# A change to a kernel

A Trainium2 kernel in raw Bass. Each change is traced through the code before it is run; then its result is given, and at the end why.

## The inputs

From the reference program:

~~~python
kernel_name = 'mk_sandwich_d1_jaxref_r2_9a5a61'
~~~

The reference program's inputs, by name, type and shape:

~~~text
L0_attn_x: float32 [2, 4096, 512]
L0_attn_w_qkv: float32 [1536, 512]
L0_attn_w_proj: float32 [512, 512]
L0_attn_b_proj: float32 [512]
L0_ffn_Wq: float32 [512, 512]
L0_ffn_Wk: float32 [512, 512]
L0_ffn_Wv: float32 [512, 512]
L0_ffn_Wqa: float32 [512, 64]
L0_ffn_Wqb: float32 [64, 512]
L0_ffn_Wka: float32 [512, 64]
L0_ffn_Wkb: float32 [64, 512]
L0_ffn_Wg1a: float32 [512, 16]
L0_ffn_Wg1b: float32 [16, 512]
L0_ffn_bg1: float32 [512]
L0_ffn_Wg2a: float32 [512, 16]
L0_ffn_Wg2b: float32 [16, 512]
L0_ffn_bg2: float32 [512]
L0_ffn_We: float32 [512, 4]
L0_ffn_Wga: float32 [512, 64]
L0_ffn_Wgb: float32 [64, 512]
L0_ffn_norm_w: float32 [64]
L0_ffn_Wo: float32 [512, 512]
~~~

## The kernel

This version passes the check below. Parts that the changes do not touch are left out, as marked.

~~~python
import concourse.bass as bass
from concourse import mybir
from contextlib import ExitStack
BATCH, SEQ, C = 2, 4096, 512
P = 128
KT = C // P
TILES = SEQ // P
GT = 4
GROUPS = TILES // GT
H1, D1 = 16, 32
H2, D2 = 8, 64
PAIRS = H2 // 2
NEXP = 4
REGION = 13060
PATHS = 1 + NEXP
LORA, GLR = 64, 16
# ... lines 17 to 21 left out
W_SCALE = 64.0
QZ_SCALE = 64.0
TINY = 1e-30
LS_SCALE = 16.0
# ... lines 26 to 37 left out
L_COLS = 2 * P + NEXP
def sandwich_kernel(nc, x_d, wqkv_d, wproj_d, bproj_d, wb_d, wl_d, ws_d, wo_d, nw_d, consts_d, out_d):
    f32, f16 = mybir.dt.float32, mybir.dt.float16
    ALU = mybir.AluOpType
    ACT = mybir.ActivationFunctionType
    X = mybir.AxisListType.X
# ... lines 44 to 49 left out
    with ExitStack() as ctx:
        def sb(name, *shape, dt=f32):
            return ctx.enter_context(nc.sbuf_tensor(name, [P, *shape], dt))
        wqk = sb("wqk", 2, KT, 2 * C, dt=f16)
        bproj = sb("bproj", C)
        wb = sb("wb", 2, KT, 3 * C, dt=f16)
        wl = sb("wl", 2, KT, L_COLS, dt=f16)
        ws = sb("ws", 2, 5, C, dt=f16)
        wo = sb("wo", 2, KT, C, dt=f16)
# ... lines 59 to 66 left out
        ident, causal, centred, halves = const("ident"), const("causal"), const("centred"), const("halves")
        blocks, score, one_rows = const("blocks"), const("score"), const("one_rows")
        mix = sb("mix", 2, KT, C, dt=f16)
        bias16 = sb("bias16", C, dt=f16)
        rk, ksum_q = sb("rk", KT), sb("ksum_q", KT)
        kden = sb("kden", KT, P)
        region = sb("region", REGION)
        region2 = sb("region2", REGION2)
        cursor = [0, 0]
        def cut(*shape, own=0, dt=f32):
            n = 1
            for k in shape:
                n *= k
            words = n // 2 if dt == f16 else n
            a = (region, region2)[own][:, cursor[own]:cursor[own] + words]
            cursor[own] += words
            if dt == f16:
                a = a.bitcast(f16)
            if len(shape) == 1:
                return a
            names = "abcd"[:len(shape)]
            return a.rearrange(f"p ({' '.join(names)}) -> p {' '.join(names)}", **dict(zip(names, shape)))
# ... lines 89 to 94 left out
        cursor[0] = 0
        moment = cut(KT, C)
        ctxT = cut(KT, P)
        cursor[0] = 2 * GT * C
        w_in = cut(KT, 2 * C)
        cursor[0] = 2 * GT * C
        mix_f = cut(KT, C)
        cursor[0] = 0
        qz, xn = cut(C), cut(2, C, dt=f16)
        xnT, qz16 = cut(2, KT, P, dt=f16), cut(2, KT, P, dt=f16)
# ... lines 105 to 107 left out
        ls16 = gch[:, 0:2 * C].bitcast(f16).rearrange("p (x a b) -> p x a b", x=2, a=2)
        v, vm = cut(2, C), cut(NEXP, C)
        ep1, em1, ep2, em2 = cut(C), cut(C), cut(C), cut(C)
        q1g, k1g, q2g, k2g = ep1, em1, ep2, em2
# ... lines 112 to 123 stand in the diff
        x4 = cut(GT, C, own=1)
        kacc = cut(2, C, own=1)
        assert cursor[1] <= REGION2, cursor
        cursor[1] = 0
# ... lines 128 to 130 left out
        cursor[1] = 0
# ... lines 132 to 134 left out
        decay = sb("decay", PAIRS, PATHS)
        exs = sb("exs", 2, PAIRS, PATHS, 2)
        og, og16, ogT = sb("og", C), sb("og16", 2, C, dt=f16), sb("ogT", 2, KT, P, dt=f16)
        osq = junk = og
# ... lines 139 to 145 stand in the diff
        xmean, wsum = sb("xmean", 1), sb("wsum", KT)
        lnv = sb("lnv", 3, 1)
        rstd = sb("rstd", 3, 1)
        lnv1, rstd1 = sb("lnv1", 1), sb("rstd1", 1)
# ... lines 150 to 156 stand in the diff
        bank = [psum[:, i, :] for i in range(8)]
        bank16 = [x.bitcast(f16) for x in bank]
        sems = {}
        def S(name):
            if name not in sems:
                sems[name] = ctx.enter_context(nc.semaphore(name))
            return sems[name]
        CREDITS = {
            "scalar": ["xT4_full", "kh_ok", "q_read", "xh_ok",
                       "xnT_ok", "low1_ok", "labi_ok", "lexp_ok", "abs_ok", "ex_ok", "ln_ok", "sig_ok",
# ... lines 167 to 178 stand in the diff
                S(name)
        def cur(n):
            return n + 2
        def prev(n):
            return n + 1
# ... lines 184 to 237 left out
        def _(pe):
            mm = nc.tensor.matmul
# ... lines 240 to 242 left out
            def mm3(out, lhs, rhs, start, stop):
# ... lines 244 to 261 stand in the diff
                if again:
# ... lines 263 to 268 left out
            def low_rank(n):
                pe.wait_ge(S("xnT_ok"), cur(n))
                for part in range(2):
                    for g in range(KT):
                        last = mm3(bank[7][:, part * P:(part + 1) * P], lambda x: wl[:, x, g, part * P:(part + 1) * P],
                            lambda x: xnT[:, x, g, :], g == 0, g == KT - 1)
                last.then_inc(S("low_pe"), 1)
# ... lines 276 to 288 stand in the diff
                mm(out, low[:, which, :], ws[:, 0, k, :], start=True, stop=False)
                return mm(out, low[:, which, :], ws[:, 1, k, :], start=False, stop=True)
            def gates(n):
                pe.wait_ge(S("low_ok"), cur(n))
                pe.wait_ge(S("am1_ok"), prev(n))
                pe.wait_ge(S("am2_ok"), prev(n))
                for k, which in ((0, 1), (1, 1), (2, 0)):
                    last = second(bank[4 + k], which, k)
                last.then_inc(S("g_pe"), 1)
            def wide(n, where, w0, done):
                for g in range(KT):
                    last = mm3(bank[where], lambda x: xnT[:, x, g, :], lambda x: wb[:, x, g, w0:w0 + C], g == 0, g == KT - 1)
                last.then_inc(S(done), 1)
# ... lines 302 to 329 stand in the diff
                    f = slice(pr * P, (pr + 1) * P)
                    for x in range(2):
                        mm(bank[1][:, pr * 10:pr * 10 + 2], ls16[:, x, 0, f], halves16[:, :], start=(x == 0), stop=(x == 1))
                    for x in range(2):
                        last = mm(bank[1][:, pr * 10 + 2:pr * 10 + 10], ls16[:, x, 1, f],
                                  hm[:, :, :].rearrange("p e h -> p (e h)"), start=(x == 0), stop=(x == 1))
# ... lines 336 to 348 stand in the diff
                    for odd in range(2):
                        h = slice(odd * D2, odd * D2 + D2)
                        last = mm(bank[where[odd]][:, pr * P:(pr + 1) * P], kT[h, pr, :], qT[h, pr, :], start=True, stop=True)
                last.then_inc(S("a_pe"), 1)
            def state_products(n, p, ahead):
                pe.wait_ge(S("vm_ok"), cur(n))
# ... lines 355 to 360 left out
                pe.wait_ge(S("e2_ok"), cur(n))
                if ahead:
                    pe.wait_ge(S("x1_ok"), cur(n + 1))
# ... lines 364 to 388 stand in the diff
                pe.wait_ge(S("og_ok"), cur(n))
# ... lines 390 to 399 left out
            def step(n, p, front=True, back=True, ahead=True):
                m, mp = n - 1, 1 - p
                if front:
                    low_rank(n)
# ... lines 404 to 425 stand in the diff
                    half_sums(n)
                if ahead:
# ... lines 428 to 436 left out
            with batches(pe) as b:
# ... lines 438 to 499 left out
                for g in range(KT):
# ... lines 501 to 507 stand in the diff
                step(n0, 0, back=False)
# ... lines 509 to 514 left out
        def _(act):
# ... lines 516 to 524 left out
            def rstd_of(n, k, src, eps):
                ac(junk[:, :], src, ACT.Square, accum_out=ss[:, k, :]).then_inc(S(f"ss{k}_ok"), 1)
                act.wait_ge(S(f"ss{k}_ok"), n + 1)
                ac(lnv[:, k, :], ss[:, k, :], ACT.Ln, bias=eps[:, :], scale=1.0 / C).then_inc(S(f"lnv{k}_ok"), 1)
                act.wait_ge(S(f"lnv{k}_ok"), n + 1)
                ac(rstd[:, k, :], lnv[:, k, :], ACT.Exp, scale=-0.5).then_inc(S(f"rstd{k}"), 1)
            def to_cols(n, dst, where, k, done):
                act.wait_ge(S("tr_pe"), n * 4 + 2 + k)
                ac(dst.rearrange("p a b -> p (a b)"), bank[where], ACT.Copy).then_inc(S(done), 1)
            def ahead_centre(n, p):
                act.wait_ge(S(f"xb{p}_in"), loads(n, p))
                ac(junk[:, :], xb[:, p, :], ACT.Copy, scale=1.0 / C, accum_out=xmean[:, :]).then_inc(S("xmean_ok"), 1)
                act.wait_ge(S("xmean_ok"), n + 1)
# ... lines 538 to 544 stand in the diff
                act.wait_ge(S("rstd1"), n + 1)
                act.wait_ge(S("t_pe"), prev(n))
                ac(xn[:, 0], x1[:, p, :], ACT.Copy, scale=rstd[:, 1, :]).then_inc(S("xnh_ok"), 1)
            def ahead_full(n, p):
                act.wait_ge(S("t_pe"), cur(n))
                act.wait_ge(S("q1_pe"), prev(n))
                ac(xnT.rearrange("p x a b -> p (x a b)"), bank16[7], ACT.Copy).then_inc(S("xnT_ok"), 1)
# ... lines 552 to 560 stand in the diff
                up, down = slice(0, LORA), slice(LORA, P)
# ... lines 562 to 564 left out
                ac(low[down, 3, :], parts[down, 1, :], ACT.Copy, scale=LOW_SCALE).then_inc(S("low1_ok"), 1)
            def front_label(n):
                act.wait_ge(S("lab_ok"), n + 1)
                act.wait_ge(S("rx_pe"), prev(n))
                ac(lab_i[:, :], ident16[:, :], ACT.Copy, scale=lab[:, :]).then_inc(S("labi_ok"), 1)
# ... lines 570 to 582 left out
            def front_sig_high(n):
                act.wait_ge(S("ls_ok"), cur(n))
                ac(ls16[:, 0].rearrange("p a b -> p (a b)"), logsig[:, 0:2, :].rearrange("p a b -> p (a b)"), ACT.Copy,
                   scale=LS_SCALE).then_inc(S("lsh_ok"), 1)
            def front_sig(n):
                ac(logsig[:, 2, :], logsig[:, 2, :], ACT.Exp).then_inc(S("sig_ok"), 1)
            def front_v(n, p):
                act.wait_ge(S("v_pe"), cur(n))
                ac(v[:, p, :], bank[1], ACT.Copy, scale=1.0 / W_SCALE).then_inc(S("v_ok"), 1)
            def front_ke(n):
                act.wait_ge(S("kd_ok"), cur(n))
                ac(kd, kd, ACT.Exp).then_inc(S("ke_ok"), 1)
            def front_exps(n):
                act.wait_ge(S("cum1_pe"), cur(n))
                act.wait_ge(S("tr_pe"), n * 4 + 1)
                act.wait_ge(S("u_pe"), prev(n))
# ... lines 599 to 606 stand in the diff
                ac(exs[:, p, :, :, :].rearrange("p a b c -> p (a b c)"), bank[1][:, 0:PAIRS * 10], ACT.Exp,
                   scale=1.0 / LS_SCALE).then_inc(S("exs_ok"), 1)
            def front_transposed(n):
# ... lines 610 to 624 stand in the diff
                act.wait_ge(S("oln_ok"), n + 1)
                ac(ors[:, :], oln[:, :], ACT.Exp, scale=-0.5).then_inc(S("ors_ok"), 1)
            def back_og(n):
                act.wait_ge(S("og_pe"), cur(n))
                act.wait_ge(S("wo_pe"), prev(n))
# ... lines 630 to 633 left out
            def step(n, p, front=True, back=True, ahead=True):
                m = n - 1
                if front:
                    front_low(n)
                    front_v(n, p)
                    front_label(n)
# ... lines 640 to 653 stand in the diff
                if back:
# ... lines 655 to 672 left out
            with batches(act) as b:
# ... lines 674 to 687 left out
                def query(g, m):
# ... lines 689 to 691 left out
                    ac(q4[:, :, m, :], bank[3].rearrange("p (t c) -> p t c", t=GT), ACT.Relu,
                       scale=1.0 / W_SCALE).then_inc(S("q_read"), 1)
# ... lines 694 to 738 left out
                n0 = b * TILES
# ... lines 740 to 755 left out
        def _(pool):
# ... lines 757 to 773 left out
            def row_sums(w, rows):
                half = C // 2
# ... lines 776 to 824 left out
            def add_keys(u):
# ... lines 826 to 839 stand in the diff
                nc.gpsimd.tensor_tensor(am1[:, :, :, :], am1[:, :, :, :], am2[:, :, :, :], ALU.add).then_inc(S("am_ok"), 1)
            def front_vm(n, p):
                pool.wait_ge(S("v_ok"), cur(n))
# ... lines 843 to 849 stand in the diff
                nc.gpsimd.tensor_tensor(kd.rearrange("p (h d) -> p h d", h=H2), kd.rearrange("p (h d) -> p h d", h=H2),
                                        kfac[:, :].unsqueeze(2).to_broadcast([P, H2, D2]), ALU.mult).then_inc(S("kr_ok"), 1)
                pool.wait_ge(S("e2_ok"), cur(n))
                pool.wait_ge(S("kr_ok"), cur(n))
                nc.gpsimd.tensor_tensor(k2g, kd, em2, ALU.mult).then_inc(S("k2g_ok"), 1)
            def front_state(n):
                pool.wait_ge(S("decay_ok"), n + 1)
# ... lines 857 to 872 stand in the diff
                    front_k2(n)
                    front_state(n)
            for b in range(BATCH):
# ... lines 876 to 891 left out
                n0 = b * TILES
# ... lines 893 to 899 left out
        def _(dve):
# ... lines 901 to 921 left out
            def heads(ap):
                return ap.rearrange("p (h d) -> p h d", h=H2)
            def wide(ap, n):
                return ap.unsqueeze(2).to_broadcast([ap.shape[0], ap.shape[1], n])
            def split(n, dst, src, high, done):
                ve.tensor_copy(dst[:, 0], src).then_inc(S(high), 1)
                dve.wait_ge(S(high), n + 1)
                ve.tensor_tensor(dst[:, 1], src, dst[:, 0], ALU.subtract).then_inc(S(done), 1)
            def ahead_residual(n, p, again=True):
                if again:
# ... lines 932 to 938 stand in the diff
            def back_masks(n):
# ... lines 940 to 946 stand in the diff
                dve.wait_ge(S("a_pe"), n * 2 + 3)
                dve.wait_ge(S("am_ok"), prev(n))
# ... lines 949 to 952 left out
            def back_carry1(n):
                dve.wait_ge(S("u_pe"), cur(n))
# ... lines 955 to 969 stand in the diff
                g, g_low, g_copy = slice(ROW_G, ROW_ONE), slice(0, 2 * GLR), slice(2 * GLR, 4 * GLR)
# ... lines 971 to 974 left out
                ve.tensor_scalar(low[g_copy, 1, :], parts[g, 0, :], LOW_SCALE, None, ALU.mult)
# ... lines 976 to 982 stand in the diff
                ve.tensor_scalar(ldiff[:, :], logits, lmax[:, :], None, ALU.subtract).then_inc(S("ldiff_ok"), 1)
# ... lines 984 to 996 stand in the diff
                dve.wait_ge(S("rr_ok"), n + 1)
                ve.tensor_scalar(rq[:, :], rr[:, :], D2 ** -0.5, None, ALU.mult).then_inc(S("rq_ok"), 1)
# ... lines 999 to 1011 stand in the diff
                dve.wait_ge(S("sil_ok"), prev(n))
                ve.scalar_tensor_tensor(flat(logsig), psum[:, 4:7, :].rearrange("p a b -> p (a b)"), 0.0, gch,
                                        ALU.min, ALU.subtract).then_inc(S("ls_ok"), 1)
            def front_sil(n, p):
                dve.wait_ge(S("sig_ok"), cur(n))
                ve.tensor_tensor(sil[:, p, :], bank[6], logsig[:, 2, :], ALU.mult).then_inc(S("sil_ok"), 1)
            def front_lslow(n):
                dve.wait_ge(S("lsh_ok"), n + 1)
                ve.scalar_tensor_tensor(flat(ls16[:, 1]), flat(logsig[:, 0:2, :]), LS_SCALE, flat(ls16[:, 0]),
# ... lines 1021 to 1032 stand in the diff
                dve.wait_ge(S("ksum_ok"), n + 1)
                ve.reciprocal(krec[:, :], ksum[:, :]).then_inc(S("krec_ok"), 1)
                dve.wait_ge(S("krec_ok"), n + 1)
                ve.tensor_scalar(kfac[:, :], krec[:, :], rr[:, :], None, ALU.mult).then_inc(S("kfac_ok"), 1)
            def front_gated_1(n):
# ... lines 1038 to 1044 stand in the diff
                dve.wait_ge(S("rq_ok"), n + 1)
                ve.scalar_tensor_tensor(q2g, bank[4], rq[:, :], ep2, ALU.mult, ALU.mult).then_inc(S("q2g_ok"), 1)
            def front_decay(n, p):
                dve.wait_ge(S("exs_ok"), cur(n))
                dve.wait_ge(S("state_ok"), prev(n))
                ve.tensor_tensor(decay[:, :, :], exs[:, 1 - p, :, :, 1], exs[:, p, :, :, 0], ALU.mult).then_inc(S("decay_ok"), 1)
            def ahead_qz(n, p):
# ... lines 1052 to 1058 stand in the diff
                dve.wait_ge(S("y_pe"), prev(n))
                split(n, qz16.rearrange("p x a b -> p x (a b)"), qz[:, :], "qzh_ok", "qz_ok")
            def back_norm(n):
                dve.wait_ge(S("osq_ok"), cur(n))
# ... lines 1063 to 1069 stand in the diff
            def back_split(n):
                dve.wait_ge(S("ogf_ok"), n + 1)
                dve.wait_ge(S("og_pe"), prev(n))
                split(n, og16[:, :, :], og[:, :], "ogh_ok", "og_ok")
            def back_out(n, p):
# ... lines 1075 to 1077 left out
                ve.scalar_tensor_tensor(ob[:, p, :], bank[7], rstd[:, 2, :], x1[:, p, :], ALU.mult, ALU.add).then_inc(S("out_ok"), 1)
            def step(n, p, front=True, back=True, ahead=True):
                m, mp = n - 1, 1 - p
# ... lines 1081 to 1087 left out
                    front_label(n)
# ... lines 1089 to 1103 stand in the diff
                    back_gated(m, mp)
# ... lines 1105 to 1121 left out
            with batches(dve) as b:
# ... lines 1123 to 1173 left out
                dve.wait_ge(S("ctx_pe"), b * 2 + 2)
# ... lines 1175 to 1182 stand in the diff
                n0 = b * TILES
                dve.wait_ge(S("mix_ok"), b * 2 + 1)
                ve.scalar_tensor_tensor(flat(mix[:, 1]), flat(mix_f), W_SCALE, flat(mix[:, 0]), ALU.mult, ALU.subtract).then_inc(S("mix_ok"), 1)
# ... lines 1186 to 1196 left out
def layouts(i):
    import numpy as np
# ... lines 1199 to 1204 stand in the diff
    low[:, ROW_G + GLR:ROW_ONE] = a["L0_ffn_Wg2a"]
    low[:, P:P + LORA] = a["L0_ffn_Wqa"]
    low[:, P + LORA:2 * P] = a["L0_ffn_Wka"]
    low[:, 2 * P:] = a["L0_ffn_We"]
    second = np.zeros((P, 5, C), np.float32)
    for gate, (w, bias) in enumerate((("L0_ffn_Wg1b", "L0_ffn_bg1"), ("L0_ffn_Wg2b", "L0_ffn_bg2"))):
        for rows in range(0, ROW_ONE, 2 * GLR):
# ... lines 1212 to 1218 stand in the diff
        lo, hi = CONSTS[name]
# ... lines 1220 to 1230 left out
    return {
        "x": np.ascontiguousarray(a["L0_attn_x"].reshape(BATCH * SEQ, C)),
        "wqkv": tiles(a["L0_attn_w_qkv"].T),
        "wproj": tiles(a["L0_attn_w_proj"].T),
        "bproj": np.ascontiguousarray(np.broadcast_to(a["L0_attn_b_proj"][None], (P, C))),
# ... lines 1236 to 1242 stand in the diff
def kernel(**inputs):
    import numpy as np
# ... lines 1245 to 1253 left out
~~~

## The check

Each version is built for the chip and then run in the instruction-level simulator with its race detector on. The run must end, and the outputs must be finite and agree with the reference within bounds. A version can fail by a data race, a semaphore race, a deadlock, NaN or inf, wrong values, a read of memory that it has not written, or a refusal by the build. The simulator fills memory that was never written with NaN and refuses most reads of bytes that still belong to an earlier tile.

## Change 1, to the kernel above

~~~diff
--- before.py
+++ after.py
@@ -112,12 +112,13 @@
         kd = cut(C)
         q1T, k1T, q2T, k2T = cut(PAIRS, P), cut(PAIRS, P), cut(PAIRS, P), cut(PAIRS, P)
         assert cursor[0] <= REGION, cursor
-        qm = cut(NEXP, PAIRS, P, own=1)
         am1, am2 = cut(2, PAIRS, P, own=1), cut(2, PAIRS, P, own=1)
-        state = cut(PAIRS, PATHS, P, own=1)
-        carry = cut(PAIRS, PATHS, D2, own=1)
         sil, x1 = cut(2, C, own=1), cut(2, C, own=1)
-        loaded_at = cursor[1]
+        state0, statex = cut(PAIRS, P, own=1), cut(PAIRS, NEXP * D2, own=1)
+        carry0, carryx = cut(PAIRS, P, own=1), cut(PAIRS, NEXP * D2, own=1)
+        osum = cut(C, own=1)
+        loaded_at = max(cursor[1], KT * 3 * C + KT * L_COLS + 5 * C)
+        cursor[1] = loaded_at
         xb, qb, ob = cut(2, C, own=1), cut(2, KT, P, own=1), cut(2, C, own=1)
         assert cursor[1] <= REGION2, cursor
         cursor[1] = loaded_at
@@ -139,7 +140,6 @@
         same_c, same_d = sb("same_c", P), sb("same_d", P, dt=f16)
         ones16 = sb("ones16", P, dt=f16)
         centred16, halves16 = sb("centred16", P, dt=f16), sb("halves16", 2, dt=f16)
-        mb = sb("mb", NEXP, P)
         lab_i = sb("lab_i", P, dt=f16)
         eps_z, eps_y = sb("eps_z", 1), sb("eps_y", 1)
         ss = sb("ss", 3, 1)
@@ -150,7 +150,7 @@
         st1, mv1 = sb("st1", 6), sb("mv1", 2)
         ones = sb("ones", 1)
         lmax, ldiff, lexp, lsum, rr, rq = sb("lmax", 1), sb("ldiff", 4), sb("lexp", 4), sb("lsum", 1), sb("rr", 1), sb("rq", 1)
-        lscore, lab, m4, hm = sb("lscore", 4), sb("lab", 1), sb("m4", 4), sb("hm", NEXP, 2, dt=f16)
+        lscore, lab, m4, hm = sb("lscore", 4), sb("lab", 1), sb("m4", 2, 4), sb("hm", NEXP, 2, dt=f16)
         kmax, ksum, krec, kfac = sb("kmax", H2), sb("ksum", H2), sb("krec", H2), sb("kfac", H2)
         oms, oln, ors = sb("oms", H2), sb("oln", H2), sb("ors", H2)
         psum = ctx.enter_context(nc.psum_tensor("psum", [P, 8, 512], f32))
@@ -167,12 +167,12 @@
                        "v_ok", "ke_ok", "e1_ok", "e2_ok", "exs_ok", "q1T_ok", "k1T_ok", "q2T_ok", "k2T_ok",
                        "osq_ok", "ogT_ok", "z_ok", "xc_ok", "xnh_ok", "x1m_ok"],
             "vector": ["xn8_ok", "xf_ok", "kl_ok", "low_ok", "x1_ok", "xn_ok", "am1_ok", "am2_ok", "carry1_ok", "carry_ok", "ldiff_ok",
-                       "same_ok", "mb_ok", "ls_ok", "lsl_ok", "sil_ok", "kd_ok", "k1g_ok", "q1g_ok", "q2g_ok",
+                       "same_ok", "osum_ok", "ls_ok", "lsl_ok", "sil_ok", "kd_ok", "k1g_ok", "q1g_ok", "q2g_ok",
                        "qz_ok", "on_ok", "og_ok", "out_ok", "hm_ok"],
             "tensor": ["xT4_pe", "q_pe", "k_pe", "moment_pe", "y_pe", "tr_pe", "a_pe", "t_pe", "u_pe", "low_pe",
-                       "inter_pe", "rx_pe", "route_pe", "g_pe", "o_pe", "k2_pe", "q1_pe", "q2_pe", "cum1_pe", "cum_pe", "sum_pe",
+                       "ia_pe", "ib_pe", "inter_pe", "rx_pe", "route_pe", "g_pe", "o_pe", "k2_pe", "q1_pe", "q2_pe", "cum1_pe", "cum_pe", "sum_pe",
                        "den_pe", "og_pe", "wo_pe", "v_pe"],
-            "gpsimd": ["kacc_ok", "qm_ok", "am_ok", "vm_ok", "kr_ok", "k2g_ok", "state_ok"],
+            "gpsimd": ["kacc_ok", "am_ok", "vm_ok", "kr_ok", "k2g_ok", "state_ok"],
         }
         for names in CREDITS.values():
             for name in names:
@@ -244,18 +244,20 @@
                 mm(out, lhs(0), rhs(0), start=start, stop=False)
                 mm(out, lhs(0), rhs(1), start=False, stop=False)
                 return mm(out, lhs(1), rhs(0), start=False, stop=stop)
-            def den(n, p, ahead=True):
+            def den(n, p, ahead=True, back=True):
                 pe.wait_ge(S(f"qb{p}_in"), loads(n, p))
+                if back:
+                    pe.wait_ge(S("sel_ok"), (n - 2) * 8 + 8)
                 if ahead:
                     pe.wait_ge(S("carry_ok"), n)
                 for g in range(KT):
-                    last = mm(bank[3][:, g * P:(g + 1) * P], kden[:, g, :], qb[:, p, g, :], start=True, stop=True)
+                    last = mm(bank[0][:, g * P:(g + 1) * P], kden[:, g, :], qb[:, p, g, :], start=True, stop=True)
                 last.then_inc(S("den_pe"), 1)
             def y_mm(n):
                 pe.wait_ge(S("qz_ok"), cur(n))
-                mm(bank[3], ones16[:, :], bias16[:, :], start=True, stop=False)
+                mm(bank[0], ones16[:, :], bias16[:, :], start=True, stop=False)
                 for g in range(KT):
-                    last = mm3(bank[3], lambda x: qz16[:, x, g, :], lambda x: mix[:, x, g, :], False, g == KT - 1)
+                    last = mm3(bank[0], lambda x: qz16[:, x, g, :], lambda x: mix[:, x, g, :], False, g == KT - 1)
                 last.then_inc(S("y_pe"), 1)
             def xn_transpose(n, again=True):
                 pe.wait_ge(S("xn_ok"), cur(n))
@@ -276,13 +278,13 @@
             def route(n):
                 pe.wait_ge(S("am1_ok"), prev(n))
                 for g in range(KT):
-                    last = mm3(bank[0][:, P:P + NEXP], lambda x: xnT[:, x, g, :], lambda x: wl[:, x, g, 2 * P:],
+                    last = mm3(bank[2][:, 0:NEXP], lambda x: xnT[:, x, g, :], lambda x: wl[:, x, g, 2 * P:],
                                g == 0, g == KT - 1)
                 last.then_inc(S("route_pe"), 1)
             def label_bc(n):
                 pe.wait_ge(S("labi_ok"), cur(n))
-                pe.wait_ge(S("ldiff_ok"), cur(n))
-                mm(bank[0][:, 0:P], ones16[:, :], lab_i[:, :], start=True, stop=True).then_inc(S("rx_pe"), 1)
+                pe.wait_ge(S("low_ok"), cur(n))
+                mm(bank[7][:, 2 * P:3 * P], ones16[:, :], lab_i[:, :], start=True, stop=True).then_inc(S("rx_pe"), 1)
             def second(out, which, k):
                 if which == 1:
                     return mm(out, low[:, 1, :], ws[:, 0, k, :], start=True, stop=True)
@@ -302,28 +304,35 @@
             def project_v(n):
                 pe.wait_ge(S("carry1_ok"), prev(n))
                 wide(n, 1, 2 * C, "v_pe")
-            def project_k2(n):
-                pe.wait_ge(S("v_ok"), cur(n))
-                second(bank[1], 3, 4).then_inc(S("k2_pe"), 1)
-            def project_k(n):
-                pe.wait_ge(S("mb_ok"), cur(n))
+            def project_k2(n, back):
+                pe.wait_ge(S("carry_ok"), prev(n))
+                if back:
+                    pe.wait_ge(S("sel_ok"), (n - 1) * 8 + 4)
+                second(bank[3], 3, 4).then_inc(S("k2_pe"), 1)
+            def project_k(n, back):
+                pe.wait_ge(S("ldiff_ok"), cur(n))
+                if back:
+                    pe.wait_ge(S("sel_ok"), (n - 1) * 8 + 4)
                 for g in range(KT):
-                    mm3(bank[0], lambda x: xnT[:, x, g, :], lambda x: wb[:, x, g, C:2 * C], g == 0, g == KT - 1)
+                    mm3(bank[2], lambda x: xnT[:, x, g, :], lambda x: wb[:, x, g, C:2 * C], g == 0, g == KT - 1)
             def project_q2(n):
                 pe.wait_ge(S("ls_ok"), cur(n))
                 second(bank[4], 2, 3).then_inc(S("q2_pe"), 1)
             def project_q1(n):
                 pe.wait_ge(S("ls_ok"), cur(n))
                 wide(n, 5, 0, "q1_pe")
-            def cumulate(n):
+            def cumulate(n, back):
+                pe.wait_ge(S("v_ok"), cur(n))
+                if back:
+                    pe.wait_ge(S("sel_ok"), (n - 1) * 8 + 8)
                 pe.wait_ge(S("lsl_ok"), cur(n))
                 pe.wait_ge(S("same_ok"), cur(n))
                 pe.wait_ge(S("hm_ok"), cur(n))
                 pe.wait_ge(S("kd_ok"), cur(n))
                 pe.wait_ge(S("carry_ok"), prev(n))
                 for gate, weights, done in ((0, centred16[:, :], "cum1_pe"), (1, same_d[:, :], "cum_pe")):
-                    mm(bank[1 + gate], weights, ls16[:, 0, gate, :], start=True, stop=False)
-                    mm(bank[1 + gate], weights, ls16[:, 1, gate, :], start=False, stop=True).then_inc(S(done), 1)
+                    mm(bank[1 + 2 * gate], weights, ls16[:, 0, gate, :], start=True, stop=False)
+                    mm(bank[1 + 2 * gate], weights, ls16[:, 1, gate, :], start=False, stop=True).then_inc(S(done), 1)
             def half_sums(n):
                 pe.wait_ge(S("e1_ok"), cur(n))
                 for pr in range(PAIRS):
@@ -336,13 +345,13 @@
                 last.then_inc(S("sum_pe"), 1)
             def transposes(n):
                 pe.wait_ge(S("sil_ok"), cur(n))
-                for src, where, ready in ((q1g, 5, "q1g_ok"), (k1g, 0, "k1g_ok"), (q2g, 4, "q2g_ok"), (k2g, 6, "k2g_ok")):
+                for src, where, ready in ((q1g, 5, "q1g_ok"), (k1g, 2, "k1g_ok"), (q2g, 4, "q2g_ok"), (k2g, 6, "k2g_ok")):
                     pe.wait_ge(S(ready), cur(n))
                     for g in range(PAIRS):
                         last = nc.tensor.transpose(bank[where][:, g * P:(g + 1) * P], src[:, g * P:(g + 1) * P], ident)
                     last.then_inc(S("tr_pe"), 1)
             def scores(n, path):
-                kT, qT, where, k_ready, q_ready = ((k1T, q1T, (0, 5), "k1T_ok", "q1T_ok"), (k2T, q2T, (4, 6), "k2T_ok", "q2T_ok"))[path]
+                kT, qT, where, k_ready, q_ready = ((k1T, q1T, (2, 5), "k1T_ok", "q1T_ok"), (k2T, q2T, (4, 6), "k2T_ok", "q2T_ok"))[path]
                 pe.wait_ge(S(q_ready), cur(n))
                 pe.wait_ge(S(k_ready), cur(n))
                 for pr in range(PAIRS):
@@ -364,25 +373,39 @@
                 for pr in range(PAIRS):
                     for odd in range(2):
                         h = 2 * pr + odd
-                        last = mm(psum[odd * D2:odd * D2 + D2, 2 + pr // 2, (pr % 2) * 256:(pr % 2) * 256 + 256],
+                        last = mm(psum[odd * D2:odd * D2 + D2, 3 * (pr // 2), (pr % 2) * 256:(pr % 2) * 256 + 256],
                                   k2g[:, h * D2:(h + 1) * D2], vm[:, :, h * D2:(h + 1) * D2], start=True, stop=True)
                 last.then_inc(S("u_pe"), 1)
-            def inter(n):
+            by_row = bank[7].rearrange("p (f o r d) -> p f o r d", f=2, o=2, r=2)
+            def inter(n, front):
+                pe.wait_ge(S("state_ok"), cur(n))
+                pe.wait_ge(S("q2T_ok"), cur(n))
+                pe.wait_ge(S("am1_ok"), cur(n))
+                pe.wait_ge(S("carry_ok"), cur(n))
+                if front:
+                    pe.wait_ge(S("ldiff_ok"), cur(n + 1))
+                for half, done in ((0, "ia_pe"), (1, "ib_pe")):
+                    if half and front:
+                        pe.wait_ge(S("v_ok"), cur(n + 1))
+                    for r in range(2):
+                        for odd in range(2):
+                            h = slice(odd * D2, odd * D2 + D2)
+                            last = mm(psum[:, 2 - 2 * half + odd, r * 256:r * 256 + 256], q2T[h, 2 * half + r, :],
+                                      statex[h, 2 * half + r, :], start=True, stop=True)
+                    last.then_inc(S(done), 1)
                 pe.wait_ge(S("out_ok"), prev(n))
-                pe.wait_ge(S("state_ok"), cur(n))
-                pe.wait_ge(S("qm_ok"), cur(n))
+                if front:
+                    pe.wait_ge(S("same_ok"), cur(n + 1))
                 for pr in range(PAIRS):
-                    for path in range(PATHS):
-                        q = q1T[:, pr, :] if path == 0 else qm[:, path - 1, pr, :]
-                        last = mm(bank[7][:, pr * P:(pr + 1) * P], q, state[:, pr, path, :],
-                                  start=(pr == 0 and path == 0), stop=False, skip_group_check=True)
+                    last = mm(by_row[:, pr // 2, :, pr % 2, :], q1T[:, pr, :], state0[:, pr, :].rearrange("p (o d) -> p o d", o=2),
+                              start=(pr == 0), stop=False, skip_group_check=True)
                 last.then_inc(S("inter_pe"), 1)
             def intra(n, p):
                 pe.wait_ge(S("am_ok"), cur(n))
                 for pr in range(PAIRS):
                     for odd in range(2):
                         h = 2 * pr + odd
-                        last = mm(bank[7][:, h * D2:(h + 1) * D2], am1[:, odd, pr, :], v[:, p, h * D2:(h + 1) * D2],
+                        last = mm(by_row[:, pr // 2, odd, pr % 2, :], am1[:, odd, pr, :], v[:, p, h * D2:(h + 1) * D2],
                                   start=False, stop=True, skip_group_check=True)
                 last.then_inc(S("o_pe"), 1)
             def og_transpose(n):
@@ -404,22 +427,22 @@
                     route(n)
                     project_v(n)
                     gates(n)
-                    project_k2(n)
                     label_bc(n)
                 if back:
-                    inter(m)
+                    inter(m, front)
                     intra(m, mp)
                 if front:
-                    project_k(n)
+                    project_k2(n, back)
+                    project_k(n, back)
                 if ahead:
-                    den(n + 1, mp)
+                    den(n + 1, mp, back=back)
                 if front:
                     project_q1(n)
                 if back:
                     og_transpose(m)
                 if front:
                     project_q2(n)
-                    cumulate(n)
+                    cumulate(n, back)
                 if back:
                     out_mm(m)
                 if front:
@@ -501,7 +524,7 @@
                     mm(bank[(1, 2, 3, 4)[g]], ctxT[:, g, :], wproj[:, g, :], start=True, stop=True).then_inc(S("mix_pe"), 1)
                 pe.wait_ge(S("mix_f_ok"), b + 1)
                 n0 = b * TILES
-                den(n0, 0, ahead=False)
+                den(n0, 0, ahead=False, back=False)
                 pe.wait_ge(S("mix_ok"), b * 2 + 2)
                 y_mm(n0)
                 xn_transpose(n0, again=False)
@@ -538,7 +561,7 @@
                 ac(xb[:, p, :], xb[:, p, :], ACT.Identity, bias=xmean[:, :], scale=-1.0).then_inc(S("xc_ok"), 1)
             def ahead_norm1(n):
                 act.wait_ge(S("y_pe"), cur(n))
-                rstd_of(n, 0, bank[3], eps_y)
+                rstd_of(n, 0, bank[0], eps_y)
             def ahead_norm2(n, p):
                 act.wait_ge(S("x1_ok"), cur(n))
                 rstd_of(n, 1, x1[:, p, :], zero_eps)
@@ -552,9 +575,9 @@
                 ac(x1[:, p, :], x1[:, p, :], ACT.Identity, bias=xmean[:, :]).then_inc(S("x1m_ok"), 1)
             def ahead_z(n):
                 act.wait_ge(S("den_pe"), cur(n))
-                ac(bank[3], bank[3], ACT.Ln, bias=eps_z[:, :]).then_inc(S("zln_ok"), 1)
+                ac(bank[0], bank[0], ACT.Ln, bias=eps_z[:, :]).then_inc(S("zln_ok"), 1)
                 act.wait_ge(S("zln_ok"), n + 1)
-                ac(bank[3], bank[3], ACT.Exp, scale=-1.0).then_inc(S("z_ok"), 1)
+                ac(bank[0], bank[0], ACT.Exp, scale=-1.0).then_inc(S("z_ok"), 1)
             def front_low(n):
                 act.wait_ge(S("low_pe"), cur(n))
                 act.wait_ge(S("q2_pe"), prev(n))
@@ -599,8 +622,8 @@
                 ac(ep1, bank[1], ACT.Exp, scale=1.0 / LS_SCALE)
                 ac(em1, bank[1], ACT.Exp, scale=-1.0 / LS_SCALE).then_inc(S("e1_ok"), 1)
                 act.wait_ge(S("cum_pe"), cur(n))
-                ac(ep2, bank[2], ACT.Exp, scale=1.0 / LS_SCALE)
-                ac(em2, bank[2], ACT.Exp, scale=-1.0 / LS_SCALE).then_inc(S("e2_ok"), 1)
+                ac(ep2, bank[3], ACT.Exp, scale=1.0 / LS_SCALE)
+                ac(em2, bank[3], ACT.Exp, scale=-1.0 / LS_SCALE).then_inc(S("e2_ok"), 1)
             def front_exs(n, p):
                 act.wait_ge(S("sum_pe"), cur(n))
                 act.wait_ge(S("state_ok"), prev(n))
@@ -610,15 +633,14 @@
                 act.wait_ge(S("inter_pe"), prev(n))
                 act.wait_ge(S("a_pe"), n * 2 + 1)
                 to_cols(n, q1T, 5, 0, "q1T_ok")
-                to_cols(n, k1T, 0, 1, "k1T_ok")
+                to_cols(n, k1T, 2, 1, "k1T_ok")
             def front_transposed2(n):
-                act.wait_ge(S("qm_ok"), prev(n))
                 to_cols(n, q2T, 4, 2, "q2T_ok")
                 to_cols(n, k2T, 6, 3, "k2T_ok")
             def back_square(n):
-                act.wait_ge(S("o_pe"), cur(n))
+                act.wait_ge(S("osum_ok"), cur(n))
                 act.wait_ge(S("og_ok"), prev(n))
-                ac(osq[:, :], bank[7], ACT.Square).then_inc(S("osq_ok"), 1)
+                ac(osq[:, :], osum, ACT.Square).then_inc(S("osq_ok"), 1)
             def back_rms(n):
                 act.wait_ge(S("oms_ok"), n + 2)
                 ac(oln[:, :], oms[:, :], ACT.Ln, bias=zero_eps[:, :], scale=1.0 / D2).then_inc(S("oln_ok"), 1)
@@ -640,14 +662,12 @@
                     front_gates(n, 0)
                     front_router(n)
                     front_gates(n, 1)
+                    front_sig_high(n)
+                if back:
+                    back_square(m)
+                    back_rms(m)
+                if front:
                     front_ke(n)
-                if back:
-                    back_square(m)
-                if front:
-                    front_sig_high(n)
-                if back:
-                    back_rms(m)
-                if front:
                     front_sig(n)
                 if ahead:
                     ahead_z(n + 1)
@@ -826,14 +846,6 @@
                 pool.wait_ge(S("kl_ok"), cur(u))
                 pool.wait_ge(S("kacc_ok"), prev(u))
                 nc.gpsimd.tensor_tensor(kacc, kacc, k16, ALU.add).then_inc(S("kacc_ok"), 1)
-            def back_qm(n):
-                pool.wait_ge(S("q2T_ok"), cur(n))
-                pool.wait_ge(S("mb_ok"), cur(n))
-                pool.wait_ge(S("state_ok"), cur(n))
-                pool.wait_ge(S("inter_pe"), prev(n))
-                for e in range(NEXP):
-                    last = nc.gpsimd.tensor_tensor(qm[:, e, :, :], q2T, mb[:, e, :].unsqueeze(1).to_broadcast([P, PAIRS, P]), ALU.mult)
-                last.then_inc(S("qm_ok"), 1)
             def back_am(n):
                 pool.wait_ge(S("am2_ok"), cur(n))
                 pool.wait_ge(S("am1_ok"), cur(n))
@@ -843,7 +855,7 @@
                 pool.wait_ge(S("hm_ok"), cur(n))
                 wait_alone(pool, S("u_pe"), prev(n))
                 for e in range(NEXP):
-                    last = nc.gpsimd.tensor_scalar(vm[:, e, :], v[:, p, :], m4[:, e:e + 1], 1.0, ALU.mult, ALU.mult)
+                    last = nc.gpsimd.tensor_scalar(vm[:, e, :], v[:, p, :], m4[:, p, e:e + 1], 1.0, ALU.mult, ALU.mult)
                 last.then_inc(S("vm_ok"), 1)
             def front_k2(n):
                 pool.wait_ge(S("kfac_ok"), n + 1)
@@ -857,16 +869,12 @@
                 pool.wait_ge(S("inter_pe"), prev(n))
                 pool.wait_ge(S("carry_ok"), prev(n))
                 pool.wait_ge(S("vm_ok"), cur(n))
-                for odd, done in ((0, "state_half"), (1, "state_ok")):
-                    h = slice(odd * D2, odd * D2 + D2)
-                    if odd:
-                        pool.wait_ge(S("state_half"), n + 1)
-                    nc.gpsimd.tensor_tensor(state[h, :, :, h], carry[h, :, :, :],
-                                            decay[h, :, :].unsqueeze(3).to_broadcast([D2, PAIRS, PATHS, D2]),
-                                            ALU.mult).then_inc(S(done), 1)
+                nc.gpsimd.tensor_tensor(state0, carry0, decay[:, :, 0].unsqueeze(2).to_broadcast([P, PAIRS, P]), ALU.mult)
+                nc.gpsimd.tensor_tensor(statex.rearrange("p a (e d) -> p a e d", e=NEXP), carryx.rearrange("p a (e d) -> p a e d", e=NEXP),
+                                        decay[:, :, 1:PATHS].unsqueeze(3).to_broadcast([P, PAIRS, NEXP, D2]),
+                                        ALU.mult).then_inc(S("state_ok"), 1)
             def step(n, p, front=True, back=True):
                 if back:
-                    back_qm(n - 1)
                     back_am(n - 1)
                 if front:
                     front_vm(n, p)
@@ -932,7 +940,7 @@
                     dve.wait_ge(S("out_ok"), n)
                 dve.wait_ge(S("rstd0"), n + 1)
                 dve.wait_ge(S("xc_ok"), cur(n))
-                ve.scalar_tensor_tensor(x1[:, p, :], bank[3], rstd[:, 0, :], xb[:, p, :], ALU.mult, ALU.subtract).then_inc(S("x1_ok"), 1)
+                ve.scalar_tensor_tensor(x1[:, p, :], bank[0], rstd[:, 0, :], xb[:, p, :], ALU.mult, ALU.subtract).then_inc(S("x1_ok"), 1)
             def ahead_low(n, p):
                 dve.wait_ge(S("xnh_ok"), cur(n))
                 ve.scalar_tensor_tensor(xn[:, 1], x1[:, p, :], rstd[:, 1, :], xn[:, 0], ALU.mult, ALU.subtract).then_inc(S("xn_ok"), 1)
@@ -940,7 +948,7 @@
                 dve.wait_ge(S("a_pe"), n * 2 + 2)
                 dve.wait_ge(S("o_pe"), prev(n))
                 for odd in range(2):
-                    last = ve.tensor_tensor(am1[:, odd, :, :], bank[(0, 5)[odd]].rearrange("p (a b) -> p a b", a=PAIRS),
+                    last = ve.tensor_tensor(am1[:, odd, :, :], bank[(2, 5)[odd]].rearrange("p (a b) -> p a b", a=PAIRS),
                                             causal.unsqueeze(1).to_broadcast([P, PAIRS, P]), ALU.mult)
                 last.then_inc(S("am1_ok"), 1)
             def back_masks2(n):
@@ -955,15 +963,32 @@
                 dve.wait_ge(S("state_ok"), cur(n))
                 for odd in range(2):
                     h = slice(odd * D2, odd * D2 + D2)
-                    last = ve.tensor_tensor(carry[h, :, 0, :], bank[1][h, 0:PAIRS * D2].rearrange("p (a b) -> p a b", a=PAIRS),
-                                            state[h, :, 0, h], ALU.add)
+                    last = ve.tensor_tensor(carry0[h, :, h], bank[1][h, 0:PAIRS * D2].rearrange("p (a b) -> p a b", a=PAIRS),
+                                            state0[h, :, h], ALU.add)
                 last.then_inc(S("carry1_ok"), 1)
             def back_carry(n):
-                for odd in range(2):
-                    h = slice(odd * D2, odd * D2 + D2)
-                    last = ve.tensor_tensor(carry[h, :, 1:PATHS, :], psum[h, 2:4, :].rearrange("p a (r e d) -> p (a r) e d", r=2, e=NEXP),
-                                            state[h, :, 1:PATHS, h], ALU.add)
+                for half in range(2):
+                    last = ve.tensor_tensor(carryx[:, 2 * half:2 * half + 2, :], bank[3 * half].rearrange("p (r c) -> p r c", r=2),
+                                            statex[:, 2 * half:2 * half + 2, :], ALU.add)
                 last.then_inc(S("carry_ok"), 1)
+            def back_select(n, p):
+                dve.wait_ge(S("osq_ok"), prev(n))
+                dve.wait_ge(S("on_ok"), prev(n))
+                for half in range(2):
+                    dve.wait_ge(S(("ia_pe", "ib_pe")[half]), cur(n))
+                    to = osum[:, half * 256:half * 256 + 256].rearrange("p (h d) -> p h d", h=H2 // 2)
+                    of = psum[:, 2 - 2 * half:4 - 2 * half, :].rearrange("p b (r e d) -> p (b r) e d", r=2, e=NEXP)
+                    for e in range(NEXP):
+                        if e == 0:
+                            step_ = ve.tensor_scalar(to, of[:, :, e, :], m4[:, p, e:e + 1], None, ALU.mult)
+                        else:
+                            dve.wait_ge(S("sel_ok"), n * 8 + half * 4 + e)
+                            step_ = ve.scalar_tensor_tensor(to, of[:, :, e, :], m4[:, p, e:e + 1], to, ALU.mult, ALU.add)
+                        step_.then_inc(S("sel_ok"), 1)
+            def back_join(n):
+                dve.wait_ge(S("o_pe"), cur(n))
+                dve.wait_ge(S("sel_ok"), n * 8 + 8)
+                ve.tensor_tensor(osum, bank[7], osum, ALU.add).then_inc(S("osum_ok"), 1)
             def front_low(n):
                 dve.wait_ge(S("low1_ok"), cur(n))
                 up, down = slice(0, LORA), slice(LORA, P)
@@ -976,7 +1001,7 @@
                 ve.scalar_tensor_tensor(low[up, 3, :], parts[down, 1, :], LOW_SCALE, low[down, 3, :], *minus).then_inc(S("low_ok"), 1)
             def front_router(n):
                 dve.wait_ge(S("route_pe"), cur(n))
-                logits = bank[0][:, P:P + NEXP]
+                logits = bank[2][:, 0:NEXP]
                 ve.reduce_max(lmax[:, :], logits, X).then_inc(S("lmax_ok"), 1)
                 dve.wait_ge(S("lmax_ok"), n + 1)
                 ve.scalar_tensor_tensor(lscore[:, :], logits, lmax[:, :], score, ALU.is_equal, ALU.mult).then_inc(S("lscore_ok"), 1)
@@ -984,13 +1009,13 @@
             def front_label(n):
                 dve.wait_ge(S("lscore_ok"), n + 1)
                 ve.reduce_max(lab[:, :], lscore[:, :], X).then_inc(S("lab_ok"), 1)
-            def front_onehot(n):
+            def front_onehot(n, p):
                 dve.wait_ge(S("lab_ok"), n + 1)
                 dve.wait_ge(S("vm_ok"), prev(n))
-                ve.tensor_scalar(m4[:, :], score, lab[:, :], None, ALU.is_equal).then_inc(S("m4_ok"), 1)
+                ve.tensor_scalar(m4[:, p, :], score, lab[:, :], None, ALU.is_equal).then_inc(S("m4_ok"), 1)
                 dve.wait_ge(S("m4_ok"), n + 1)
                 dve.wait_ge(S("sum_pe"), prev(n))
-                ve.tensor_tensor(hm[:, :, :], wide(m4[:, :], 2), halves.unsqueeze(1).to_broadcast([P, NEXP, 2]), ALU.mult).then_inc(S("hm_ok"), 1)
+                ve.tensor_tensor(hm[:, :, :], wide(m4[:, p, :], 2), halves.unsqueeze(1).to_broadcast([P, NEXP, 2]), ALU.mult).then_inc(S("hm_ok"), 1)
             def front_prob(n):
                 dve.wait_ge(S("lexp_ok"), cur(n))
                 ve.reciprocal(rr[:, :], lsum[:, :]).then_inc(S("rr_ok"), 1)
@@ -999,13 +1024,9 @@
             def front_masks(n):
                 dve.wait_ge(S("rx_pe"), cur(n))
                 dve.wait_ge(S("cum_pe"), prev(n))
-                row = bank[0][:, 0:P]
+                row = bank[7][:, 2 * P:3 * P]
                 ve.scalar_tensor_tensor(same_d[:, :], row, lab[:, :], centred, ALU.is_equal, ALU.mult)
                 ve.scalar_tensor_tensor(same_c[:, :], row, lab[:, :], causal, ALU.is_equal, ALU.mult).then_inc(S("same_ok"), 1)
-                dve.wait_ge(S("qm_ok"), prev(n))
-                for e in range(NEXP):
-                    last = ve.tensor_scalar(mb[:, e, :], row, float(NEXP - e), None, ALU.is_equal)
-                last.then_inc(S("mb_ok"), 1)
             def front_logsig(n):
                 dve.wait_ge(S("ln_ok"), cur(n))
                 dve.wait_ge(S("sum_pe"), prev(n))
@@ -1021,12 +1042,12 @@
                                         ALU.mult, ALU.subtract).then_inc(S("lsl_ok"), 1)
             def front_kmax(n):
                 dve.wait_ge(S("k2_pe"), cur(n))
-                ve.reduce_max(kmax[:, :], heads(bank[1]), X).then_inc(S("kmax_ok"), 1)
+                ve.reduce_max(kmax[:, :], heads(bank[3]), X).then_inc(S("kmax_ok"), 1)
             def front_kdiff(n):
                 dve.wait_ge(S("kmax_ok"), n + 1)
                 dve.wait_ge(S("kr_ok"), prev(n))
                 dve.wait_ge(S("k2g_ok"), prev(n))
-                ve.tensor_tensor(heads(kd), heads(bank[1]), wide(kmax[:, :], D2), ALU.subtract).then_inc(S("kd_ok"), 1)
+                ve.tensor_tensor(heads(kd), heads(bank[3]), wide(kmax[:, :], D2), ALU.subtract).then_inc(S("kd_ok"), 1)
             def front_kfac(n):
                 dve.wait_ge(S("ke_ok"), cur(n))
                 ve.reduce_sum(ksum[:, :], heads(kd), X).then_inc(S("ksum_ok"), 1)
@@ -1038,7 +1059,7 @@
                 dve.wait_ge(S("e1_ok"), cur(n))
                 dve.wait_ge(S("q1_pe"), cur(n))
                 ve.scalar_tensor_tensor(q1g, bank[5], D2 ** -0.5 / W_SCALE, ep1, ALU.mult, ALU.mult).then_inc(S("q1g_ok"), 1)
-                ve.scalar_tensor_tensor(k1g, bank[0], 1.0 / W_SCALE, em1, ALU.mult, ALU.mult).then_inc(S("k1g_ok"), 1)
+                ve.scalar_tensor_tensor(k1g, bank[2], 1.0 / W_SCALE, em1, ALU.mult, ALU.mult).then_inc(S("k1g_ok"), 1)
             def front_gated_q2(n):
                 dve.wait_ge(S("e2_ok"), cur(n))
                 dve.wait_ge(S("q2_pe"), cur(n))
@@ -1052,7 +1073,7 @@
                 dve.wait_ge(S("z_ok"), cur(n))
                 for g in range(KT):
                     last = ve.scalar_tensor_tensor(qz[:, g * P:(g + 1) * P], qb[:, p, g, :], ksum_q[:, g:g + 1],
-                                                   bank[3][:, g * P:(g + 1) * P], ALU.mult, ALU.mult)
+                                                   bank[0][:, g * P:(g + 1) * P], ALU.mult, ALU.mult)
                 last.then_inc(S("qzf_ok"), 1)
             def ahead_qz_split(n):
                 dve.wait_ge(S("qzf_ok"), n + 1)
@@ -1063,7 +1084,7 @@
                 ve.reduce_sum(oms[:, :], heads(osq[:, :]), X).then_inc(S("oms_ok"), 1)
             def back_normed(n, p):
                 dve.wait_ge(S("ors_ok"), n + 1)
-                ve.tensor_tensor(heads(og[:, :]), heads(bank[7]), wide(ors[:, :], D2), ALU.mult).then_inc(S("on_ok"), 1)
+                ve.tensor_tensor(heads(og[:, :]), heads(osum), wide(ors[:, :], D2), ALU.mult).then_inc(S("on_ok"), 1)
             def back_gated(n, p):
                 dve.wait_ge(S("on_ok"), cur(n))
                 ve.tensor_tensor(og[:, :], og[:, :], sil[:, p, :], ALU.mult).then_inc(S("ogf_ok"), 1)
@@ -1089,15 +1110,21 @@
                 if back:
                     back_carry(m)
                 if front:
-                    front_onehot(n)
+                    front_onehot(n, p)
                     front_masks(n)
-                    front_kmax(n)
-                    front_kdiff(n)
+                if back:
+                    back_select(m, mp)
+                if front:
                     front_prob(n)
                     front_logsig(n)
                 if back:
+                    back_join(m)
+                if front:
+                    front_kmax(n)
+                if back:
                     back_norm(m)
                 if front:
+                    front_kdiff(n)
                     front_lslow(n)
                 if back:
                     back_normed(m, mp)
@@ -1175,8 +1202,8 @@
                 ve.scalar_tensor_tensor(ctxT, bank[0].rearrange("p (g m) -> p g m", g=KT), 1.0 / W_SCALE,
                                         blocks.unsqueeze(1).to_broadcast([P, KT, P]), ALU.mult, ALU.mult).then_inc(S("ctx_ok"), 1)
                 dve.wait_ge(S("late_split"), 1)
-                ve.memset(state, 0.0)
-                ve.memset(carry, 0.0).then_inc(S("carry_zero"), 1)
+                ve.memset(carry0, 0.0)
+                ve.memset(carryx, 0.0).then_inc(S("carry_zero"), 1)
                 dve.wait_ge(S("carry_zero"), b + 1)
                 dve.wait_ge(S("mix_f_ok"), b + 1)
                 ve.tensor_scalar(flat(mix[:, 0]), flat(mix_f), W_SCALE, None, ALU.mult).then_inc(S("mix_ok"), 1)
@@ -1199,6 +1226,7 @@
     def tiles(w):
         return np.ascontiguousarray(w.reshape(w.shape[0] // P, P, w.shape[1]).transpose(1, 0, 2))
     a = {k: np.asarray(v) for k, v in i.items()}
+    by_row = np.arange(C).reshape(2, 2, 2, D2).transpose(0, 2, 1, 3).reshape(C)
     low = np.zeros((C, L_COLS), np.float32)
     low[:, 0:LORA] = a["L0_ffn_Wga"]
     low[:, ROW_G:ROW_G + GLR] = a["L0_ffn_Wg1a"]
@@ -1212,7 +1240,7 @@
             second[rows + gate * GLR:rows + gate * GLR + GLR, gate] = a[w]
         second[ROW_ONE:ROW_ONE + 2, gate] = a[bias]
     for k, w in ((2, "L0_ffn_Wgb"), (3, "L0_ffn_Wqb"), (4, "L0_ffn_Wkb")):
-        second[0:LORA, k] = second[LORA:, k] = a[w]
+        second[0:LORA, k] = second[LORA:, k] = a[w][:, by_row] if k == 2 else a[w]
     cst = np.zeros((P, N_CONSTS), np.float32)
     s, t = np.arange(P)[:, None], np.arange(P)[None, :]
     def put(name, value):
@@ -1236,7 +1264,7 @@
         "wb": tiles(np.concatenate([a["L0_ffn_Wq"], a["L0_ffn_Wk"], a["L0_ffn_Wv"]], 1)),
         "wl": tiles(low),
         "ws": second,
-        "wo": tiles(a["L0_ffn_Wo"]),
+        "wo": tiles(a["L0_ffn_Wo"][by_row]),
         "nw": np.ascontiguousarray(np.tile(a["L0_ffn_norm_w"], 2)[:, None]),
         "consts": cst,
     }
~~~

### Trace

1. The diff, hunk by hunk.
- Cuts: `qm`, `state` and `carry` go. `state0/statex`, `carry0/carryx` and `osum` come, and `loaded_at` becomes a max.
- `mb` goes and `m4` gains a parity axis.
- Credits gain `osum_ok`, `ia_pe`, `ib_pe` and lose `mb_ok`, `qm_ok`. `sel_ok` is uncredited.
- PE: `den` and `y_mm` go bank 3→0, `route`, `k` and the k1 transposes and scores 0→2, the label to bank 7 columns 256:384, `k2` 1→3, the second cumulate 2→3, expert products to banks 0 and 3. `inter` is rewritten into banks 2,3 then 0,1, plus bank 7 in a new column order. `project_k2` moves after `intra`.
- ACT: bank numbers follow, `back_square` reads `osum`, and `front_ke` moves after `back_rms`.
- Pool: `back_qm` goes, and the state is two full-partition products.
- DVE: `back_select` and `back_join` are added, mask rows dropped, `front_kmax` and `front_kdiff` moved.
- Host: `by_row` permutes `Wgb` columns and `Wo` rows.

2. Space in region 2. am1 and am2 take 2048 words, sil and x1 bring 4096, state0 512 and statex 1024 give 5632, the carries 7168, osum 7680. The other operand is 4·1536+4·260+5·512 = 9744, so `loaded_at` is 9744. It was 2048+2048+2560+1280+2048 = 9984. Everything above it moves down, so the assert is easier. The second operand matches the sizes of wb, wl and ws; the staging cuts themselves are left out. The first steady DVE write there follows `dve.wait_ge(S("late_split"), 1)`, and am, x1, sil and osum come later on that queue.

3. Is anything in the new state unwritten? `state0` and `statex` are no longer cleared, but Pool writes all of each from carry × decay. `carry0` and `carryx` are both cleared. Carry updates touch only `carry0[h, :, h]`, so its off-diagonal blocks stay 0 and `state0` stays block diagonal. `statex[h, pr, e·64+d]` needs no zeros. Each Q7 core finishes its share of the first product before the second, so `state_ok` on the second covers both.

4. Indices of the expert path. `state_products` writes head 2pr+odd at partitions odd·64, bank 3·(pr//2), column (pr%2)·256. `back_carry` half 0 reads bank 0 for pairs 0,1, and half 1 reads bank 3 for pairs 2,3. In `inter`, half 0 writes bank 2+odd and half 1 writes bank 0+odd, at column r·256 for pair 2·half+r. `of` merges (b r) with strides 512 and 256, which merge cleanly, so slot order is (odd, r). `osum` is therefore (f, o, r, d), the same as `by_row` on bank 7.

5. Row tiles: q2T[h] with odd 0 and odd 1 uses array rows 0–63 and 64–127. The Trainium skill's PSUM page warns that different row tiles must not write one bank together. Here odd picks the bank: 2 against 3, and 0 against 1. The hazard is avoided by construction.

6. Bank 7 bits: pair 0 has start=True and clears the bank's bits. Pairs 1..3 write disjoint columns with clear bits and overwrite. The four pairs × two odds × 64 fill 512 columns, and `intra` then adds at the same columns.

7. Host order. numpy maps old (f, r, o, d) to (f, o, r, d), and old head 4f+2r+o agrees with 2pr+odd. The gate (k=2) feeds bank 6, `sil`, multiplied with `og` in the same order. `Wo[by_row]` undoes it, and `nw` repeats each 64 rows. The log gates are k=0,1 and stay in order. Values agree: masking q2 before the product equals selecting the product per token.

8. `m4` parity. Step n writes `m4[:, p]`, then `back_select(m, mp)` reads the other slot. Pool `vm(n,p)` reads slot p after `hm_ok`. Slot p's earlier readers were the `hm` product of n−2 and select(n−2) on DVE, the latter waited through join's `sel_ok`, and vm(n−2), waited through `vm_ok` prev.

9. `sel_ok` counts. Tile 0: e=0 gives 1, e=1 waits 1, e=3 waits 3; half 1 waits 5, 6, 7; join waits 8. Tile 32: starts at 256, join waits 264. `den(n+1)` waits (n−1)·8+8, the whole of tile m. `project_k` and `project_k2` wait +4 (half 0). At n=33, +8 is 264, correct. All increments come from DVE in sequence.

10. Bank 0 by turns: products(m) → carry; ib(m) waits `carry_ok`; den(n+1) waits all of sel(m); z, qz, y, norm1, x1; products(n) wait `x1_ok` cur(n+1). With no ahead, `cumulate` has waited sel +8. In the first step of a batch den(n0+1) skips sel, but x1(n0) was read before `xnT_ok`, which `low_rank(n0)` awaits. In the prelude, den(n0) follows `mix_f_ok`, after ctx was read from bank 0.

11. Bank 1: project_v waits `carry1_ok`, ib waits `v_ok` of n, cumulate waits sel +8. Bank 2: route waits `am1_ok`, ia waits `ldiff_ok` of n, project_k waits sel +4, k1 transposes wait `k1g_ok`. Bank 3: ia after `carry_ok`, k2 after sel +4, cumulate after `kd_ok`, products after `e2_ok`. Does the og transpose use one of the renumbered banks? That line is left out.

12. Bank 7: the label waits `low_ok`, which comes after `low1_ok`, so both readers of parts are done. `inter` waits `same_ok` of n before overwriting. With back=False the next writer is the xn transpose, whose `xn_ok` is issued by DVE after `front_masks(n)`.

13. WAR on `q2T`, with `qm_ok` dropped: `front_transposed` waits `inter_pe` prev and `a_pe` n·2+1, covering both PE readers, and Pool no longer reads it. For `osum`: select waits `osq_ok` and `on_ok` prev, both credited.

14. Cycle hunt for step n. PE: label needs `labi_ok`, `low_ok`; ia needs `carry_ok`; the bank 7 part needs `same_ok`; DVE gives carry, then masks, then select, in that order. DVE logsig needs ACT gates, which precede in ACT. Join needs `o_pe`, whose PE waits are already met. ACT sig_high needs `ls_ok`, before join; square needs `osum_ok`; rms needs `back_norm`, whose predecessor kmax needs `k2_pe`, issued after intra with sel +4 met. `front_ke` needs `kd_ok`, given before `back_normed`. `og_transpose` precedes cumulate and needs nothing from it. No cycle appears. In the last step the front waits are skipped.

15. Operands: each DVE select has one PSUM input, an SBUF [P,1] scalar and SBUF `to`. Join has one PSUM input. Pool touches SBUF only. og aliases junk; ACT's later junk writers keep their place after `back_square`, in lines left out.

16. Weighing: layout, counts, bank hand-overs and queue orders all close on printed lines. The riskiest access is ib into banks 0 and 1 between carry and den; it closes on `pe.wait_ge(S("sel_ok"), (n - 2) * 8 + 8)` and `v_ok`. What remains is the unseen bank of the og transpose and the unseen step tails. The forecast is a pass.

Verdict before the run: it passes the check (chance of passing: 80 in 100).

### Result

The version passed the check. It also gave the right result on a Trainium2 chip.

## Why change 1 passed

A near version failed with a data race:

~~~text
RaceCondition: Serialization hazard (Pool instruction with Q7 core 4 reading SBUF partitions 64-79 then Pool instruction with Q7 core 0 reading SBUF partitions 64-79): the earlier instruction is Pool instruction #132 and engine Pool is only synchronized with Pool instructions through #131 when the current instruction issues; two Q7 cores both reading, or both writing, the same 16 SBUF partitions at the same time can corrupt data and hang the Pool engine (seen on trn2 hardware). Make the Pool engine wait for the earlier instruction's completion before it issues the current one.
Earlier instruction:
[cut]
~~~

From that version to this one (the hunks that bear on the fault; 8 others are left out):

~~~diff
--- before.py
+++ after.py
@@ -116,5 +116,5 @@
         sil, x1 = cut(2, C, own=1), cut(2, C, own=1)
         state0, statex = cut(PAIRS, P, own=1), cut(PAIRS, NEXP * D2, own=1)
-        carry0, carryx = cut(PAIRS, D2, own=1), cut(PAIRS, NEXP * D2, own=1)
+        carry0, carryx = cut(PAIRS, P, own=1), cut(PAIRS, NEXP * D2, own=1)
         osum = cut(C, own=1)
         loaded_at = max(cursor[1], KT * 3 * C + KT * L_COLS + 5 * C)
@@ -869,8 +870,5 @@
                 pool.wait_ge(S("carry_ok"), prev(n))
                 pool.wait_ge(S("vm_ok"), cur(n))
-                for odd in range(2):
-                    h = slice(odd * D2, odd * D2 + D2)
-                    nc.gpsimd.tensor_tensor(state0[h, :, h], carry0[h, :, :],
-                                            decay[h, :, 0].unsqueeze(2).to_broadcast([D2, PAIRS, D2]), ALU.mult)
+                nc.gpsimd.tensor_tensor(state0, carry0, decay[:, :, 0].unsqueeze(2).to_broadcast([P, PAIRS, P]), ALU.mult)
                 nc.gpsimd.tensor_tensor(statex.rearrange("p a (e d) -> p a e d", e=NEXP), carryx.rearrange("p a (e d) -> p a e d", e=NEXP),
                                         decay[:, :, 1:PATHS].unsqueeze(3).to_broadcast([P, PAIRS, NEXP, D2]),
@@ -966,10 +964,12 @@
                 for odd in range(2):
                     h = slice(odd * D2, odd * D2 + D2)
-                    last = ve.tensor_tensor(carry0[h, :, :], bank[1][h, 0:PAIRS * D2].rearrange("p (a b) -> p a b", a=PAIRS),
+                    last = ve.tensor_tensor(carry0[h, :, h], bank[1][h, 0:PAIRS * D2].rearrange("p (a b) -> p a b", a=PAIRS),
                                             state0[h, :, h], ALU.add)
                 last.then_inc(S("carry1_ok"), 1)
             def back_carry(n):
-                ve.tensor_tensor(carryx.rearrange("p (a r) c -> p a (r c)", a=2), psum[:, 0:4:3, :],
-                                 statex.rearrange("p (a r) c -> p a (r c)", a=2), ALU.add).then_inc(S("carry_ok"), 1)
+                for half in range(2):
+                    last = ve.tensor_tensor(carryx[:, 2 * half:2 * half + 2, :], bank[3 * half].rearrange("p (r c) -> p r c", r=2),
+                                            statex[:, 2 * half:2 * half + 2, :], ALU.add)
+                last.then_inc(S("carry_ok"), 1)
             def back_select(n, p):
                 dve.wait_ge(S("osq_ok"), prev(n))
~~~

The easiest place to break was `front_state` on Pool. The changed kernel keeps every state product on all partitions from start 0: `nc.gpsimd.tensor_tensor(state0, carry0, decay[:, :, 0]...)`.

The near version split `state0` by `h = slice(odd * D2, odd * D2 + D2)`. Cores are counted from the operand's start, so the `odd` = 1 product, starting at 64, gives core 0 partitions 64-79. A full-width instruction gives those to core 4.

The message names core 4, then core 0. Pool #132 is likely the `k2g` product: it reads `kd` and `em2` on all partitions, the preceding one is awaited through `kr_ok`, and `front_state` never waits on `k2g_ok`. The rule comes from the message. The GPSIMD page supports it: consecutive Pool instructions are no barrier between cores.

The older passing kernel also split by halves, but `pool.wait_ge(S("state_half"), n + 1)` stood before the odd half. Removing that wait is safe only because the split went too. The full width needs `carry0` with `P` columns per pair, its off-diagonal blocks cleared by `ve.memset(carry0, 0.0)` and left alone by `carry0[h, :, h]`.

The trace in hindsight. The forecast was right. 

Step 3 comes closest to deciding it: both state products run unsplit and `state_ok` on the second covers both. It never says that each core keeps the same 16 partitions because the operands start at partition 0. Neither it nor step 14 lists the removed `state_half` wait, so the real risk is only partly closed.

Step 5 rightly closes the row-tile hazard. The near version's `inter` is not printed.

Steps 2, 11, 12, 14, 15 and 16 leaned in part on left-out lines: staging, the og transpose's bank, the place of `xn_ok`, step tails and later junk writers. The pass removes these doubts for this version.

To carry over. When a change drops a semaphore wait between Pool instructions or alters their partition slices, work out each operand's Q7 core map from its start partition.
